# A change to a kernel

A Trainium2 kernel in raw Bass. Each change is traced through the code before it is run; then its result is given, and at the end why.

## The inputs

From the reference program:

~~~python
kernel_name = 'mk_adaln_d1_jaxref_r4_6c6e47'
_drawn_inputs = setup_inputs
def setup_inputs(seed: int=0):
    np.random.seed(seed)
    _w = jnp.asarray
    def _L0_attn_setup():
        import jax, jax.numpy as jnp
        import numpy as np
        D_MODEL = 256
        N_HEADS = 16
        HEAD_DIM = D_MODEL // N_HEADS
        NEG_INF = jnp.float32(-1e+30)
        def _alibi_causal_mask(S, dtype):
            q = jnp.arange(S)[:, None]
            k = jnp.arange(S)[None, :]
            return jnp.where(k <= q, -(q - k).astype(dtype), NEG_INF)
        key = jax.random.key(seed)
        ks = jax.random.split(key, 5)
        B, S, D = (4, 512, D_MODEL)
        scale = 1.0 / np.sqrt(D)
        x = jax.random.normal(ks[0], (B, S, D), dtype=jnp.float32)
        w_qkv = jax.random.normal(ks[1], (3 * D, D), dtype=jnp.float32) * scale
        b_qkv = jnp.zeros((3 * D,), dtype=jnp.float32)
        w_out = jax.random.normal(ks[2], (D, D), dtype=jnp.float32) * scale
        b_out = jnp.zeros((D,), dtype=jnp.float32)
        return {'x': x, 'w_qkv': w_qkv, 'b_qkv': b_qkv, 'w_out': w_out, 'b_out': b_out}
    _L0_attn_in = _L0_attn_setup()
    def _L0_ffn_setup():
        import jax, jax.numpy as jnp
        import numpy as np
        TOP_P = 0.3
        key = jax.random.key(seed)
        k1, k2, k3, k4 = jax.random.split(key, 4)
        B, S, D, H, E = (4, 1024, 256, 256, 8)
        x = jax.random.normal(k1, (B, S, D), dtype=jnp.float32)
        gate_W = jax.random.normal(k2, (E, D), dtype=jnp.float32) / np.float32(np.sqrt(D))
        expert_W = jax.random.normal(k3, (E, H, D), dtype=jnp.float32) / np.float32(np.sqrt(D))
        out_W = jax.random.normal(k4, (D, H), dtype=jnp.float32) / np.float32(np.sqrt(H))
        return {'x': x, 'gate_W': gate_W, 'expert_W': expert_W, 'out_W': out_W}
    _L0_ffn_in = _L0_ffn_setup()
    _L0_c = _w((lambda *s: np.random.randn(*s).astype(np.float32) * 0.05)(32, 256))
    _L0_wmod = _w((lambda *s: np.random.randn(*s).astype(np.float32) * 0.05)(256, 6 * 256) * 256 ** (-0.5))
    _d = {'L0_attn_x': _L0_attn_in['x'], 'L0_attn_w_qkv': _L0_attn_in['w_qkv'], 'L0_attn_b_qkv': _L0_attn_in['b_qkv'], 'L0_attn_w_out': _L0_attn_in['w_out'], 'L0_attn_b_out': _L0_attn_in['b_out'], 'L0_ffn_gate_W': _L0_ffn_in['gate_W'], 'L0_ffn_expert_W': _L0_ffn_in['expert_W'], 'L0_ffn_out_W': _L0_ffn_in['out_W'], 'L0_c': _L0_c, 'L0_wmod': _L0_wmod}
    _x0 = _d['L0_attn_x']
    _d['L0_attn_x'] = jax.random.normal(jax.random.fold_in(jax.random.key(seed), 1), (32, 512, 256), dtype=_x0.dtype)
    del _x0
    return _d
def setup_inputs(seed=0):
    import zlib
    import numpy as np
    out = dict(_drawn_inputs(seed))
    spreads = {'L0_attn_b_qkv': (0.0, 0.294), 'L0_attn_b_out': (0.0, 0.32)}
    factors = {}
    for name, (base, spread) in spreads.items():
        noise = np.random.default_rng([zlib.crc32(name.encode()), seed]).standard_normal(out[name].shape)
        drawn = base * np.exp(spread * noise) if base else spread * noise
        out[name] = jnp.asarray(drawn.astype(out[name].dtype))
    for name, factor in factors.items():
        out[name] = (out[name] * factor).astype(out[name].dtype)
    return out
~~~

## The kernel

This version passes the check below. Parts that the changes do not touch are left out, as marked.

~~~python
from contextlib import ExitStack
import numpy as np
import concourse.bass as bass
from concourse import mybir
F32 = mybir.dt.float32
F16 = mybir.dt.float16
BF16 = mybir.dt.bfloat16
ALU = mybir.AluOpType
ACT = mybir.ActivationFunctionType
AX = mybir.AxisListType
P = 128
WS = 16.0
# ... lines 13 to 17 left out
PE_AT = {
# ... lines 19 to 22 left out
    4: [(0, "qk", 0, 1), (0, "qk", 1, 1), (1, "t2", 0, -2)],
    5: [(1, "t2", 1, -2), (1, "v", 0, 1)],
    6: [(0, "mt", 2, 0), (2, "gate", 0, -2)],
    7: [(0, "pv", 0, 0), (3, "qk", 2, 1), (3, "moe", 0, -2)],
    8: [(3, "mt", 3, 0)],
    9: [(0, "qk", 3, 1), (3, "moe", 1, -2)],
    10: [],
    11: [(0, "pv", 1, 0), (3, "moe", 2, -2)],
    12: [],
    13: [(0, "moe", 3, -2)],
    14: [(0, "v", 1, 1), (0, "mt", 0, 1)],
    15: [(0, "pv", 2, 0)],
}
BANK = {("ta", 0): 1, ("ta", 1): 0, ("mt", 1): 1, ("qk", 0): 1, ("qk", 1): 0, ("t2", 0): 1, ("t2", 1): 0,
        ("mt", 2): 0, ("v", 0): 1, ("gate", 0): 0, ("qk", 2): 0, ("moe", 0): 1, ("mt", 3): 0, ("qk", 3): 1,
        ("moe", 1): 0, ("moe", 2): 0, ("moe", 3): 1, ("mt", 0): 1, ("v", 1): 0, ("out", 0): 0, ("out", 1): 0,
        ("pv", 0): 1, ("pv", 1): 1, ("pv", 2): 0, ("pv", 3): 1}
ACT_AT = {
# ... lines 41 to 43 left out
    4: [(0, "qk_hi", 0, 1), (0, "qk_hi", 1, 1), (1, "hf_c", 0, -2), (1, "hh_c", 0, -2), (2, "hf_c", 1, -2),
# ... lines 45 to 56 left out
DVE_AT = {
# ... lines 58 to 60 left out
    4: [(0, "qk_lo", 0, 1), (1, "qk_lo", 1, 1), (1, "invert", 0, -1)],
    5: [(0, "rmax", 2, 0)],
    6: [(1, "gate_max", 0, -2), (3, "gate_rest", 0, -2)],
    7: [(3, "bn_a", 0, 2), (3, "bn_a", 1, 2), (3, "rmax", 3, 0)],
    8: [(0, "qk_lo", 2, 1), (0, "zs", 0, -2)],
    10: [(0, "qk_lo", 3, 1), (1, "bn_a", 2, 2), (2, "zs", 1, -2), (2, "bn_a", 3, 2)],
    11: [(0, "ag_a", 0, 2)],
    12: [(3, "zs", 2, -2)],
    13: [(1, "zs", 3, -2), (1, "rmax", 0, 1)],
}
POOL_AT = {
# ... lines 72 to 74 left out
    1: [(0, "finish", 1, -1), (0, "x1", 0, 0), (0, "x1", 1, 0), (0, "spread", 0, 2), (0, "spread", 1, 2)],
    6: [(0, "spread", 2, 2)],
}
SP_AT = {
# ... lines 79 to 81 left out
    1: [(0, "load_stack", 2, 2), (0, "load_aug", 0, 2), (0, "store_ou", 1, 1), (0, "store_res", 0, -1),
        (0, "store_ou", 2, 1), (0, "load_gb", 0, 0), (0, "load_stack", 3, 2), (0, "load_ga", 0, 1),
        (0, "load_aug", 1, 2), (0, "store_ou", 3, 1)],
# ... lines 85 to 93 stand in the diff
ST_ROWS = 50
STACK_DMAS = 4
NEG = -1e30
def build(nc, x, w_qkv, b_qkv, w_out, b_out, gate_w, expert_w, out_w, cond, wmod,
          ident_d, mask_d, kaug_d, qaug_d, out):
    NB, S, D = x.shape
    H, HD = 16, 16
    QT = S // P
    DC = D // P
    E = gate_w.shape[0]
    HP = H // 2
    assert (S, D, QT, DC) == (512, 256, 4, 2) and E == 8
    ctx = ExitStack()
    with ctx:
        def sb(name, shape, dt):
            return ctx.enter_context(nc.sbuf_tensor(name, shape, dt))
        def sem(name):
            return ctx.enter_context(nc.semaphore(name))
        def dram(name, shape, dt):
            return nc.dram_tensor(name, shape, dt, kind="Internal").ap()
        ps = ctx.enter_context(nc.psum_tensor("ps", [P, 8, 512], F32))
        ST, MX, MISC = 0, 3, 6
# ... lines 116 to 121 left out
        moe_hi = sb("moe_hi", [P, DC, 2 * D], F16)
        moe_lo = sb("moe_lo", [P, DC, 2 * D], F16)
        gw_hi = sb("gw_hi", [P, DC, E], F16)
        gw_lo = sb("gw_lo", [P, DC, E], F16)
        bqk = sb("bqk", [P, 4], F32)
        bv = sb("bv", [P, DC], F32)
        modT = sb("modT", [P, NB, 8], F32)
# ... lines 129 to 160 left out
        x1 = sb("x1", [P, QT, D], F32)
        xn_c = sb("xn_c", [P, QT, D], F32)
# ... lines 163 to 167 left out
        hf_c = sb("hf_c", [P, DC, S], F32)
# ... lines 169 to 171 left out
        gsub = sb("gsub", [P, QT, E], F32)
        gexp = sb("gexp", [P, QT, E], F32)
        gsum = sb("gsum", [P, QT], F32)
        grec = sb("grec", [P, QT], F32)
        gp = sb("gp", [P, QT, E], F32)
        gtop = sb("gtop", [P, QT, E], F32)
# ... lines 178 to 181 left out
        zs = sb("zs", [P, QT, D], F32)
        zg = sb("zg", [P, QT, D], F32)
        res = sb("res", [P, QT, D], F32)
# ... lines 185 to 187 left out
        def lend(rows, *dims):
            size = int(np.prod(dims))
            got = spare[0:rows, taken[0]:taken[0] + size]
            taken[0] += size
            if len(dims) == 2:
                got = got.rearrange("p (a b) -> p a b", a=dims[0])
# ... lines 194 to 207 stand in the diff
        qk_d = dram("qk_d", [2, 2, P, 3, S], F16)
        ou_d = dram("ou_d", [4 * P, S], F32)
        rz_d = dram("rz_d", [H, S], F32)
        rows_d = dram("rows_d", [NB, 3 * D], F32)
        block = ctx.enter_context(nc.Block())
        s = {}
        def sm(name):
# ... lines 215 to 221 stand in the diff
                     "stack_loaded2", "stack_loaded3", "mxt_ready",
                     "v_ready", "v_evicted", "va_ready", "mx_ready", "mx_read", "mt_ready", "nm_ready",
                     "aug_loaded", "st_ready", "exp_done", "pv_done", "ou_ready", "ou_stored",
# ... lines 225 to 230 left out
        def wait(eng, name, value):
            if value > 0:
                eng.wait_ge(s[name], value)
        READ = {"ta": ("hha_ready", 2), "qk": ("qk_lo", 4), "mt": ("nm_ready", 4), "t2": ("hhc_ready", 2),
                "gate": ("gate_step", 8), "moe": ("zs_ready", 4), "v": ("v_evicted", 2), "out": ("ot_ready", 2),
                "pv": ("ou_ready", 4)}
        def live(b):
            return 0 <= b < NB
        def iterations(eng, one, first=-2):
# ... lines 240 to 250 stand in the diff
        def before(name, n, b):
            at = [k for k, x in enumerate(SIDE) if x[1:3] == (name, n)][0]
            i = b - SIDE[at][3]
# ... lines 254 to 260 stand in the diff
            return (i + 1, t - 8) if t >= 8 else (i, t + 8)
        CHUNK = [[(0, 0, 1), (1, 1, 1), (2, 2, 1), (3, 3, 1)], [(0, 1, 3), (2, 3, 1)], [(1, 2, 2)]]
        PCOL = {0: 4 * P, 1: 8 * P, 2: 7 * P}
        BLOCKS = [4, 4, 2]
        MX_AT = [(0, 5), (11, 1), (7, 1)]
# ... lines 266 to 272 left out
        def _(sp):
            def ld(name, dst, src, **kw):
                sp.dma_start(dst, src, **kw).then_inc(s[name], 16)
            ld("ld_c", c_nat, cond)
            ld("ld_c", ident[:], ident_d)
            sp.dma_start(xa[:], x[0].rearrange("(t p) d -> p t d", p=P)).then_inc(s["xa_loaded"], 16)
            wm = wmod.rearrange("(k p) n -> p k n", p=P)
            ld("ld_m", wm_nat[:, :, 0:2 * D], wm[:, :, 0:2 * D])
# ... lines 281 to 298 stand in the diff
                sp.dma_start(xa[:], x[b].rearrange("(t p) d -> p t d", p=P)).then_inc(s["xa_loaded"], 16)
            def store_qk(b, n):
                wait(sp, "qk_lo", b * 4 + n + 1)
                for g in (n // 2 * 2, n // 2 * 2 + 1):
                    wait(sp, f"stack_loaded{g}", b * STACK_DMAS * 16)
                both = 1 - n % 2
                sp.dma_start(qk_d[n % 2, n // 2, :, both:both + 2, :], qk_st[:, n % 2]).then_inc(
                    s[f"qk_stored{n}"], 16)
                sp.dma_start(qk_d[n % 2, n // 2, :, 2 * (n % 2), :], qk_st[:, n % 2, 0]).then_inc(s[f"qk_stored{n}"], 16)
            def load_stack(b, g):
                c, at = g // 2, 64 * (g % 2)
# ... lines 310 to 314 left out
                src = qk_d[:, c, at:at + 64].rearrange("k (a j r) l t -> k a j (r l) t", a=2, j=2)
                for j in range(2):
                    rows = slice(HALF * j, HALF * j + PARTS)
                    sp.dma_start(qs[rows, pr, :], src[0, :, j].rearrange("a r t -> r a t")).then_inc(done, 16)
                    sp.dma_start(kz[rows, pr, :], src[1, :, j].rearrange("a r t -> r a t")).then_inc(done, 16)
# ... lines 320 to 333 left out
            def load_o(b, _):
                wait(sp, "ou_stored", (b + 1) * 64)
                wait(sp, "om_ready", b * 2)
                src = ou_d.rearrange("(h r) t -> r h t", r=32)[0:HD]
# ... lines 338 to 342 left out
            def load_rz(b, _):
                wait(sp, "rz_stored", (b + 1) * 16)
                wait(sp, "om_ready", b * 2)
                src = rz_d.rearrange("(o h) t -> o h t", o=1).broadcast_to([HD, H, S])
                sp.dma_start(rz[:].rearrange("p c t -> p (c t)"), src).then_inc(s["rz_loaded"], 16)
            def load_c(b, _):
# ... lines 349 to 354 stand in the diff
                sp.dma_start(ga_bc[:], src).then_inc(s["ga_loaded"], 16)
            def load_gb(b, _):
                wait(sp, "zg_ready", b * 2)
                wait(sp, "rows_stored", 16)
                sp.dma_start(gb_bc[:], rows_d[b:b + 1, 2 * D:3 * D].broadcast_to([P, D])).then_inc(
                    s["gb_loaded"], 16)
            def store_res(b, _):
                wait(sp, "res_ready", (b + 1) * 2)
                sp.dma_start(out[b].rearrange("(t p) d -> p t d", p=P), res[:]).then_inc(s["res_stored"], 16)
            steps = dict(load_stack=load_stack, store_ou=store_ou, load_gb=load_gb, load_aug=load_aug, load_c=load_c,
                         store_qk=store_qk, load_a=load_a, load_z=load_z, load_o=load_o, load_ga=load_ga, store_rz=store_rz,
# ... lines 366 to 374 stand in the diff
        @block.tensor
        def _(pe):
            mm = nc.tensor.matmul
            def turn(n, src, rows=P):
                return nc.tensor.transpose(ps[:, n // 4, (n % 4) * P:(n % 4) * P + rows], src, ident[0:rows, 0:rows])
            pe.wait_ge(s["ld_c"], C_LOADS * 16)
            pe.wait_ge(s["set_dve"], SILU)
            for c in range(DC):
                x_ = turn(22 + c, c_silu[:, c * P:(c + 1) * P], NB)
            x_.then_inc(s["set_pe"], 1)
            def modulation(bank, first, parts):
                for n, part in enumerate(parts):
                    for c in range(DC):
                        for k in range(DC):
                            col = part * D + c * P
                            x_ = mm(ps[:, bank, (2 * n + c) * NB:(2 * n + c + 1) * NB], wm_nat[:, k, col:col + P],
                                    c_silu_t[:, k, :], start=(k == 0), stop=(k == DC - 1))
                x_.then_inc(s["set_pe"], 1)
            pe.wait_ge(s["ld_m"], 16)
            pe.wait_ge(s["set_dve"], SILU_T)
            modulation(5, 0, (1, 0))
            pe.wait_ge(s["ld_q"], Q_LOADS * 16)
            for n in range(12):
                x_ = turn(n, wq_nat[:, n % 6, n // 6 * P:(n // 6 + 1) * P])
                if n % 4 == 3:
                    x_.then_inc(s["set_pe"], 1)
            def modulation_b():
                pe.wait_ge(s["ld_w"], W_LOADS * 16)
# ... lines 403 to 428 stand in the diff
                    x_ = mm(dst, a, b, start=(n == 0), stop=(n == len(pairs) - 1))
                return x_
            def to(name, n, b):
# ... lines 432 to 440 stand in the diff
                for t in range(QT):
                    x_ = nc.tensor.transpose(dst[:, t * P:(t + 1) * P], xn_a[:, t, n * P:(n + 1) * P], ident[:])
                x_.then_inc(s["ta_ready"], 1)
            def t2(b, n):
                dst = to("t2", n, b)
                wait(pe, "xnc_ready", (b + 1) * QT)
                for t in range(QT):
# ... lines 448 to 453 stand in the diff
                w = slice(col, col + P)
                pairs = []
                for c in range(DC):
                    pairs += [(wqkv_hi[:, c, w], hh_a[:, c, :]), (wqkv_hi[:, c, w], hl_a[:, c, :]),
# ... lines 458 to 463 stand in the diff
                    t = slice((2 * n + u) * P, (2 * n + u + 1) * P)
                    pairs = []
# ... lines 466 to 468 left out
                    x_ = products(dst[:, u * D:(u + 1) * D], pairs)
                x_.then_inc(s["v_ready"], 1)
            def mt(b, n):
                dst = to("mt", n, b)
                wait(pe, "mxt_ready", b * 4 + n + 1)
                nc.tensor.transpose(dst[0:16, 0:P], mxt[:, n, :], ident[:]).then_inc(s["mt_ready"], 1)
            def out_(b, n):
                dst = to("out", n, b)
                wait(pe, "ol_ready", (b + 1) * 2)
                for u in range(2):
# ... lines 479 to 483 left out
                    x_ = products(dst[:, u * D:(u + 1) * D], pairs)
                x_.then_inc(s["out_ready"], 1)
            def gate(b, _):
                dst = to("gate", 0, b)
                wait(pe, "hlc_ready", (b + 1) * 2)
                for u in range(QT):
# ... lines 490 to 492 left out
                        pairs += [(hh_c[:, c, t], gw_hi[:, c, :]), (hh_c[:, c, t], gw_lo[:, c, :]),
                                  (hl_c[:, c, t], gw_hi[:, c, :])]
# ... lines 495 to 500 stand in the diff
                pairs = []
                for c in range(DC):
                    pairs += [(hh_c[:, c, t], moe_hi[:, c, :]), (hh_c[:, c, t], moe_lo[:, c, :]),
                              (hl_c[:, c, t], moe_hi[:, c, :])]
                products(dst, pairs).then_inc(s["moe_ready"], 1)
            def score(b, h, n, m):
                rows = slice(HALF * (h % 2), HALF * (h % 2) + ST_ROWS)
                half = slice(HALF * (h % 2), HALF * (h % 2) + HALF)
                bank = ps[:, ST + n, :]
                if n == 0 and m < 2:
                    x_ = mm(bank.rearrange("p (t k) -> p t k", t=QT)[:, :, HALF * m:HALF * m + HALF], mask_key(2 + m)[half],
                            EYE[half].rearrange("p (t k) -> p t k", t=QT), start=(m == 0), stop=False)
                else:
                    kt, qt, w = CHUNK[n][m - 2 if n == 0 else m]
                    col = sum(c[2] for c in CHUNK[n][:m - 2 if n == 0 else m]) * P
                    x_ = mm(bank[:, col:col + w * P], kz[rows, h // 2, kt * P:(kt + 1) * P],
                            qs[rows, h // 2, qt * P:(qt + w) * P], start=(n > 0), stop=(n > 0 or m == 5))
                if m == (MOVES[n] if n < 2 else 1) - 1:
                    x_.then_inc(s["st_ready"], 1)
            def row_score(b, pos, h, n, m):
                rows = slice(HALF * (h % 2), HALF * (h % 2) + MX_ROWS)
                half = slice(HALF * (h % 2), HALF * (h % 2) + HALF)
                bank = ps[:, MX + n, :]
                if n == 0 and m < 2:
                    x_ = mm(bank.rearrange("p (t k) -> p t k", t=QT)[:, :, HALF * m:HALF * m + HALF], mask_key(m)[half],
                            EYE[half].rearrange("p (t k) -> p t k", t=QT), start=(m == 0), stop=False)
                else:
                    qt, kt, w, col = ROWS_AT[n][m - 2 if n == 0 else m]
                    x_ = mm(bank[:, col * P:(col + w) * P], qs[rows, h // 2, qt * P:(qt + 1) * P],
                            kz[rows, h // 2, kt * P:(kt + w) * P], start=(n > 0), stop=(n > 0 or m == 5))
                if m == MOVES[n] - 1:
                    x_.then_inc(s["mx_ready"], 1)
            def both(i, t, n):
                bm, pos = max_at(i, t)
                hm = pos ^ 1
                if live(i):
# ... lines 537 to 539 left out
                if live(bm):
                    if pos % 4 == 0 and n == 0:
                        wait(pe, f"stack_loaded{pos // 4}", (bm + 1) * STACK_DMAS * 16)
                    wait(pe, "mx_read", bm * 48 + 3 * pos + n - 2)
                for m in range(MOVES[n]):
                    if live(i) and not (n == 2 and m == 1):
                        score(i, t, n, m)
                    if live(bm):
                        row_score(bm, pos, hm, n, m)
            def weigh(b, g):
                dst = to("pv", g, b)
                wait(pe, "exp_done", b * 48 + 12 * (g + 1))
                wait(pe, "va_ready", b * 4 + g + 1)
                for kt in range(QT):
                    w = (QT - 1 - kt) * P
                    for j in range(4):
                        h = 4 * g + j
                        x_ = mm(dst[32 * j:32 * j + 32, kt * P:(kt + 1) * P], va[:, kt, h, :],
                                prob[:, h % 8, kt * P:(kt + 1) * P], start=(kt == 0), stop=(kt == QT - 1))
                    if w:
                        for j in range(4):
                            h = 4 * g + j
# ... lines 562 to 585 stand in the diff
            act.wait_ge(s["ld_c"], C_LOADS * 16)
            nc.scalar.activation(c_exp, c_nat, ACT.Exp, scale=-1.0).then_inc(s["set_act"], 1)
            act.wait_ge(s["set_ready"], 2)
            act.wait_ge(s["set_dve"], MOD_A)
            def exp(b, h, n):
# ... lines 591 to 593 left out
                at, w = [(0, 512), (512, 512), (1024, 256)][n]
                nc.scalar.activation(prob[:, h % 8, at:at + w], ps[:, ST + n, 0:w], ACT.Exp,
                                     scale=1.0 / FS).then_inc(s["exp_done"], 1)
            def turned(name, ready, mod, hf, hh, hf_sem, hh_sem, hl_sem, users):
                def full(b, n):
                    wait(act, ready, b * 2 + n + 1)
                    wait(act, hl_sem, b * 2)
                    nc.scalar.activation(hf[:, n, :], ps[:, MISC + BANK[name, n], :], ACT.Identity,
                                         bias=modT[:, b, mod + 2 + n:mod + 3 + n],
                                         scale=modT[:, b, mod + n:mod + n + 1]).then_inc(s[hf_sem], 1)
                def high(b, n):
                    wait(act, ready, b * 2 + n + 1)
                    for user, per in users:
                        wait(act, user, b * per)
                    nc.scalar.activation(hh[:, n, :], ps[:, MISC + BANK[name, n], :], ACT.Identity,
                                         bias=modT[:, b, mod + 2 + n:mod + 3 + n],
# ... lines 610 to 615 stand in the diff
                    wait(act, f"qk_stored{n - 2}", (b + 1) * 32)
                else:
                    wait(act, f"qk_stored{n + 2}", b * 32)
                nc.scalar.activation(qk_st[:, k, 0, :], ps[:, MISC + BANK["qk", n], :], ACT.Identity,
                                     bias=bqk[:, 2 * k + n // 2:2 * k + n // 2 + 1]).then_inc(s["qk_hi"], 1)
            def vst_(b, n):
                wait(act, "v_ready", b * 2 + n + 1)
                wait(act, "va_ready", b * 4)
                nc.scalar.activation(vst[:, 2 * n:2 * n + 2, :],
                                     ps[:, MISC + BANK["v", n], :].rearrange("p (u d) -> p u d", u=2),
                                     ACT.Copy, scale=1.0 / WS).then_inc(s["v_evicted"], 1)
            def negm_(b, n):
                wait(act, "mt_ready", b * 4 + n + 1)
                wait(act, "aug_loaded", (b * 4 + n) * 16)
                nc.scalar.activation(negm[:], ps[0:16, MISC + BANK["mt", n], 0:P], ACT.Copy,
                                     scale=-1.0 / FS).then_inc(s["nm_ready"], 1)
            def z0_(b, n):
# ... lines 633 to 635 left out
                nc.scalar.activation(z0[:, n, :], ps[:, MISC + BANK["moe", n], 0:D], ACT.Copy,
                                     scale=scl[:, 0, n:n + 1]).then_inc(s["z0_ready"], 1)
            def sums_out(b, g):
# ... lines 639 to 641 left out
                nc.scalar.activation(ou[:, g, :], ps[:, MISC + BANK["pv", g], :], ACT.Copy).then_inc(s["ou_ready"], 1)
# ... lines 643 to 646 left out
            def o_hi(b, c):
                wait(act, "om_ready", b * 2 + c + 1)
                wait(act, "out_ready", b * 2)
                wait(act, "ol_ready", b * 2)
# ... lines 651 to 660 stand in the diff
            hf_c_, hh_c_ = turned("t2", "t2_ready", 4, hf_c, hh_c, "hfc_ready", "hhc_ready", "hlc_ready",
                                  [("moe_ready", 4), ("gate_ready", 1)])
            steps = dict(hf_a=hf_a_, hh_a=hh_a_, hf_c=hf_c_, hh_c=hh_c_, qk_hi=qk_hi, vst=vst_, negm=negm_, z0=z0_,
# ... lines 664 to 666 left out
        def _(dve):
            v = nc.vector
            k = [0]
            def step(ins):
                k[0] += 1
                ins.then_inc(s["set_dve"], 1)
                dve.wait_ge(s["set_dve"], k[0])
# ... lines 674 to 679 left out
            def aggregate(st, mv, ve, nm, names, norm, rs):
                s_st, s_ag, s_rdy = names
                def whole(b, _):
# ... lines 683 to 688 left out
                    v.tensor_scalar(ve[:], mv[:, :, 1], EPS, None, ALU.add).then_inc(s[s_rdy], 1)
                    v.tensor_scalar(nm[:], mv[:, :, 0], -1.0, None, ALU.mult).then_inc(s[s_rdy], 1)
                return whole
            def qk_lo(b, n):
                wait(dve, "qk_hi", b * 4 + n + 1)
                kk = n % 2
                v.scalar_tensor_tensor(qk_st[:, kk, 1, :], ps[:, MISC + BANK["qk", n], :],
                                       bqk[:, 2 * kk + n // 2:2 * kk + n // 2 + 1], qk_st[:, kk, 0, :], ALU.add,
                                       ALU.subtract).then_inc(s["qk_lo"], 1)
            def ot_(b, n):
# ... lines 699 to 701 left out
                v.tensor_tensor(ot[:, 2 * n:2 * n + 2, :], ps[:, MISC + BANK["out", n], :].rearrange("p (u d) -> p u d", u=2),
                                ga_bc[:, 0:1, :].broadcast_to([P, 2, D]), ALU.mult).then_inc(s["ot_ready"], 1)
            def zs_(b, n):
                wait(dve, "z0_ready", b * 4 + n + 1)
                wait(dve, "zg_ready", b * 2)
                v.scalar_tensor_tensor(zs[:, n, :], ps[:, MISC + BANK["moe", n], D:2 * D], scl[:, 1, n:n + 1], z0[:, n, :],
                                       ALU.mult, ALU.add).then_inc(s["zs_ready"], 1)
            def did(b, m):
                wait(dve, "gate_step", b * 8 + m)
            def spread8(a):
                return a[:].rearrange("p (t o) -> p t o", o=1).broadcast_to([P, QT, E])
            def gate_max(b, _):
                lg = ps[:, MISC + BANK["gate", 0], 0:QT * E].rearrange("p (t e) -> p t e", t=QT)
# ... lines 715 to 718 left out
            def gate_sum(b, _):
                wait(dve, "gate_exp", b + 1)
                v.tensor_reduce(gsum[:], gexp[:], AX.X, ALU.add).then_inc(s["gate_step"], 1)
# ... lines 722 to 728 left out
            def gate_count(b, _):
                did(b, 6)
                v.tensor_reduce(gcnt[:], gtop[:], AX.X, ALU.add).then_inc(s["gate_step"], 1)
                did(b, 7)
                v.tensor_scalar(gcnt0[:], gcnt[:], -1.0 / WS, float(E) / WS, ALU.mult, ALU.add).then_inc(s["gate_step"], 1)
# ... lines 734 to 740 left out
            def gate_rest(b, _):
# ... lines 742 to 745 left out
            def maxima(b, pos, n):
                g, h = pos // 4, pos ^ 1
                at = (h % 2) * 2 + h % 4 // 2
                wait(dve, "mx_ready", b * 48 + 3 * pos + n + 1)
                bank = ps[:, MX + n, 0:BLOCKS[n] * P]
                first, apart = MX_AT[n]
                v.tensor_reduce(mxp[:, g % 2, at, first:first + apart * (BLOCKS[n] - 1) + 1:apart],
                                bank.rearrange("p (m k) -> p m k", k=P), AX.X, ALU.max).then_inc(s["mx_read"], 1)
# ... lines 754 to 762 left out
            steps = dict(
                bn_a=stats(xa, st_a, "xa_loaded", 16, "lna_stats", "xna_ready"),
                bn_c=stats(x1, st_c, "x1_ready", 2, "lnc_stats", "xnc_ready"),
                ag_a=aggregate(st_a, mv_a, ve_a, nm_a, ("lna_stats", "lna_aggr", "lna_ready"), "xna_ready", "rsa_ready"),
                ag_c=aggregate(st_c, mv_c, ve_c, nm_c, ("lnc_stats", "lnc_aggr", "lnc_ready"), "xnc_ready", "rsc_ready"),
                qk_lo=qk_lo, ot=ot_, zs=zs_, gate_max=gate_max, gate_rest=gate_rest, gate_sum=gate_sum, gate_p=gate_p,
                gate_count=gate_count, gate_scale=gate_scale, invert=invert, rmax=rows_max)
            dve.wait_ge(s["ld_c"], C_LOADS * 16)
            dve.wait_ge(s["set_act"], 1)
            step(v.tensor_scalar(c_exp, c_exp, 1.0, None, ALU.add))
            step(v.reciprocal(c_exp, c_exp))
            step(v.tensor_tensor(c_silu, c_exp, c_nat, ALU.mult))
            assert k[0] == SILU
            dve.wait_ge(s["set_pe"], PE_SILU_T)
            flat = ps[:].rearrange("p a b -> p (a b)")
            for c in range(DC):
                step(v.tensor_copy(c_silu_t[:, c, :], flat[:, (22 + c) * P:(22 + c) * P + NB]))
            assert k[0] == SILU_T
            for t in range(QT):
                steps["bn_a"](0, t)
            steps["ag_a"](0, 0)
            def mods(bank, first):
                for n in range(2):
                    src = ps[:, bank, 2 * n * NB:2 * (n + 1) * NB].rearrange("p (c b) -> p c b", c=2)
                    at = first + 2 * n
                    step(v.tensor_scalar(modT[:, :, at:at + 2].rearrange("p b c -> p c b"), src,
                                         1.0 if n % 2 == 0 else 0.0, None, ALU.add))
            def split(hi, lo, src):
                step(v.tensor_scalar(hi, src, WS, None, ALU.mult))
                step(v.scalar_tensor_tensor(lo, src, WS, hi, ALU.mult, ALU.subtract))
            dve.wait_ge(s["set_pe"], PE_MOD_A)
            mods(5, 0)
            assert k[0] == MOD_A
            for n in range(3):
                dve.wait_ge(s["set_pe"], PE_QKV + n + 1)
                at = slice(n * 512, (n + 1) * 512)
                split(wqkv_hi[:].rearrange("p c n -> p (c n)")[:, at], wqkv_lo[:].rearrange("p c n -> p (c n)")[:, at],
                      ps[:, n, :])
            assert k[0] == WQKV
            dve.wait_ge(s["ld_q"], Q_LOADS * 16)
            step(v.tensor_scalar(bqk[:], b_raw, WS, None, ALU.mult))
            step(v.tensor_copy(mk[:], m_nat))
            assert k[0] == FIRST
            dve.wait_ge(s["set_ready"], 2)
            def mods_b():
                dve.wait_ge(s["set_pe"], PE_MOD_B)
                mods(3, 4)
                assert k[0] == MOD_B
                dve.wait_ge(s["ld_w"], W_LOADS * 16)
                for u in range(DC):
                    step(v.tensor_copy(wo_p[:, u, :].rearrange("p (c r a) -> p c r a", c=DC, r=HD),
                                       wo_nat[:, u, :].rearrange("p (a c r) -> p c r a", c=DC, r=HD)))
                assert k[0] == WO_P
            def split_weights():
                dve.wait_ge(s["set_pe"], PE_TURNED)
                split(wo_hi[:].rearrange("p c n -> p (c n)"), wo_lo[:].rearrange("p c n -> p (c n)"), ps[:, 0, :])
                step(v.tensor_copy(wo_f.rearrange("p c n -> p (c n)"), ps[:, 0, :]))
# ... lines 820 to 829 stand in the diff
                step(v.tensor_scalar(g_abs, g_abs, 0.25, None, ALU.max))
                step(v.tensor_tensor(g_abs, g_abs, g_sgn, ALU.mult))
# ... lines 832 to 856 stand in the diff
            q = nc.gpsimd
            def norm(b, xt, xn, ve, nm, rs, ready, rs_sem, xn_sem, turned_sem):
# ... lines 859 to 862 left out
                for t in range(QT):
                    q.tensor_scalar(xn[:, t, :], xt[:, t, :], nm[:, t:t + 1], rs[:, t:t + 1], ALU.add,
# ... lines 865 to 872 left out
            def spread(b, g):
                wait(pool, "v_evicted", (b + 1) * 2)
                wait(pool, "pv_done", b * 4 - (3 - g))
                q.tensor_scalar(va[:, :, 4 * g:4 * g + 4, 0:HD],
                                vst[:, :, 64 * g:64 * g + 64].rearrange("p t (h d) -> p t h d", h=4),
                                1.0, 0.0, ALU.mult, ALU.add).then_inc(s["va_ready"], 1)
# ... lines 879 to 888 left out
            def add_bias(b, _):
# ... lines 890 to 892 left out
                q.tensor_tensor(xg[:], xc[:], ga_bc[:, 1:2, :].broadcast_to([P, QT, D]), ALU.add).then_inc(s["xg_ready"], 1)
            def residual(b, n):
# ... lines 895 to 899 left out
                q.tensor_tensor(x1[:, 2 * n:2 * n + 2, :], ot[:, 2 * n:2 * n + 2, :], xg[:, 2 * n:2 * n + 2, :],
                                ALU.add).then_inc(s["x1_ready"], 1)
            def finish(b, n):
# ... lines 903 to 906 left out
                q.tensor_tensor(zg[:, t, :], zs[:, t, :], gb_bc[:].rearrange("p (o d) -> p o d", o=1).broadcast_to([P, 2, D]),
# ... lines 908 to 910 left out
                q.tensor_tensor(res[:, t, :], zg[:, t, :], x1[:, t, :], ALU.add).then_inc(s["res_ready"], 1)
            def one(i):
                for t in range(SLOTS):
                    play(i, t, POOL_AT, steps)
            steps = dict(
                norm_a=lambda b, _: norm(b, xa, xn_a, ve_a, nm_a, rs_a, "lna_ready", "rsa_ready", "xna_ready", "ta_ready"),
                norm_c=lambda b, _: norm(b, x1, xn_c, ve_c, nm_c, rs_c, "lnc_ready", "rsc_ready", "xnc_ready", "t2_ready"),
                hl_a=lo_part("hfa_ready", "hha_ready", "hla_ready", hf_a, hh_a, hl_a, [("v_ready", 2), ("qk_ready", 4)]),
                hl_c=lo_part("hfc_ready", "hhc_ready", "hlc_ready", hf_c, hh_c, hl_c, [("moe_ready", 4), ("gate_ready", 1)]),
                spread=spread, om=normalise, ol=o_lo, xg=add_bias, x1=residual, finish=finish)
            q.memset(neg_half[:], -0.5).then_inc(s["set_ready"], 1)
            pool.wait_ge(s["set_ready"], 1)
            steps["norm_a"](0, 0)
            q.memset(va[:], 1.0)
            q.memset(mxp[:], -3e38).then_inc(s["set_ready"], 1)
            pool.wait_ge(s["set_ready"], 2)
# ... lines 927 to 929 left out
def constants():
    at = np.arange(P)
# ... lines 932 to 953 left out
~~~

## The check

Each version is built for the chip and then run in the instruction-level simulator with its race detector on. The run must end, and the outputs must be finite and agree with the reference within bounds. A version can fail by a data race, a semaphore race, a deadlock, NaN or inf, wrong values, a read of memory that it has not written, or a refusal by the build. The simulator fills memory that was never written with NaN and refuses most reads of bytes that still belong to an earlier tile.

## Change 1, to the kernel above

~~~diff
--- before.py
+++ after.py
@@ -85,9 +85,10 @@
     2: [(0, "load_z", 0, 1), (0, "load_o", 0, 1)],
     3: [(0, "load_c", 0, 2), (0, "store_rz", 0, 1)],
 }
-C_LOADS, Q_LOADS, W_LOADS = 2, 3, 8
-SILU, SILU_T, MOD_A, WQKV, FIRST, MOD_B, WO_P, WEIGHTS, GAIN, ROWS = 3, 5, 7, 13, 15, 17, 19, 28, 35, 41
-PE_SILU_T, PE_MOD_A, PE_QKV, PE_MOD_B, PE_TURNED, PE_MOE = 1, 2, 2, 6, 7, 8
+C_LOADS, Q_LOADS, W_LOADS, X_LOADS = 2, 3, 4, 7
+SILU, SILU_T, MOD_A, WQKV, FIRST, MOD_B, WO_P, WEIGHTS, GAIN, ROWS = 3, 5, 7, 13, 15, 17, 19, 27, 35, 41
+LATE = {("gate", 0): GAIN, ("moe", 0): GAIN + 2, ("moe", 1): GAIN + 4, ("moe", 2): ROWS}
+PE_SILU_T, PE_MOD_A, PE_QKV, PE_MOD_B, PE_TURNED, PE_LATE = 1, 2, 2, 6, 7, 7
 HALF = 64
 PARTS = 48
 MX_ROWS = 49
@@ -194,14 +195,23 @@
             if len(dims) == 3:
                 got = got.rearrange("p (a b c) -> p a b c", a=dims[0], b=dims[1])
             return got
+        def rows_of(buf, rows, first, *dims):
+            got = buf[:].rearrange("p a b -> p (a b)")[0:rows, first:first + int(np.prod(dims))]
+            if len(dims) == 2:
+                got = got.rearrange("p (a b) -> p a b", a=dims[0])
+            if len(dims) == 3:
+                got = got.rearrange("p (a b c) -> p a b c", a=dims[0], b=dims[1])
+            return got
         wq_nat, wo_nat, ow_nat = lend(P, 6, D), lend(P, DC, D), lend(P, DC, D)
-        ex_nat, g_nat, c_nat = lend(P, 2, DC, D), lend(E, D), lend(NB, D)
-        wm_nat, b_raw, bo_bc = lend(P, DC, 6 * D), lend(P, 4), lend(NB, D)
-        c_exp, c_silu, c_silu_t = lend(NB, D), lend(NB, D), lend(P, DC, NB)
-        g_sgn, g_abs = lend(NB, 2 * D), lend(NB, 2 * D)
-        mrow = res[:].rearrange("p a b -> p (a b)")[0:NB, 0:3 * D]
+        g_nat, c_nat, wm_nat, b_raw = lend(E, D), lend(NB, D), lend(P, DC, 5 * D), lend(P, 4)
+        c_exp, c_silu = lend(NB, D), lend(NB, D)
+        ex_nat = rows_of(zg, P, 0, 2, DC, D)
+        wg_nat = rows_of(x1, P, 0, DC, 2, D)
+        mrow = rows_of(res, NB, 0, 3 * D)
+        c_silu_t, bv_rep = rows_of(xn_c, P, 0, DC, NB), rows_of(xn_c, P, 64, DC, NB)
+        bo_bc, g_sgn = rows_of(xn_c, NB, 128, D), rows_of(xn_c, NB, 384, 2 * D)
+        g_abs = rows_of(hf_c, NB, 0, 2 * D)
         wo_p = oc[:, 0, :].rearrange("p (k d) -> p k d", k=DC)
-        bv_rep = lend(P, DC, NB)
         wo_f = zs[:, 2:4, :]
         m_nat = om[:].rearrange("p a b -> p (a b)")[:, 0:4 * P + 4 * HALF]
         ow_t = zs[:, 0:2, :]
@@ -215,7 +225,7 @@
             if name not in s:
                 s[name] = sem(name)
             return s[name]
-        for name in ("ld_c", "ld_m", "ld_q", "ld_w", "set_dve", "set_pe", "set_act", "set_ready", "rows_stored", "kaug_loaded",
+        for name in ("ld_c", "ld_m", "ld_q", "ld_w", "ld_x", "set_dve", "set_pe", "set_act", "set_ready", "rows_stored", "kaug_loaded",
                      "xa_loaded", "lna_stats", "lna_aggr", "lna_ready", "rsa_ready", "xna_ready",
                      "ta_ready", "hfa_ready", "hha_ready", "hla_ready", "qk_ready", "qk_hi", "qk_lo",
                      "qk_stored0", "qk_stored1", "qk_stored2", "qk_stored3", "stack_loaded0", "stack_loaded1",
@@ -240,11 +250,13 @@
             for i in range(first, NB + 2):
                 one(i)
         early = ("load_a", "bn_a", "ag_a", "norm_a")
-        def play(i, t, table, steps, part=None):
+        def play(i, t, table, steps, part=None, late={}):
             for place in range(4):
                 for at, name, n, off in table.get(t, []):
                     if at == place and live(i + off) and not (name in early and i + off == 0):
                         steps[name](i + off, n)
+                    elif at == place and i + off == -2 and (name, n) in late:
+                        late[name, n]()
                 if part is not None and place < 3:
                     part(i, t, place)
         SIDE = [(t, name, n, off) for t in range(SLOTS) for at, name, n, off in sorted(PE_AT.get(t, []), key=lambda x: x[0])]
@@ -254,7 +266,7 @@
             for back in range(1, 3 * len(SIDE)):
                 laps, k = divmod(at - back, len(SIDE))
                 _, other, m, off = SIDE[k]
-                if BANK[other, m] == BANK[name, n] and live(i + off + laps):
+                if BANK[other, m] == BANK[name, n] and (live(i + off + laps) or i + off + laps == -2 and (other, m) in LATE):
                     return other, m, i + off + laps
             return None
         def max_at(i, t):
@@ -281,18 +293,20 @@
             ld("ld_q", wq_nat, w_qkv.rearrange("(k p) d -> p k d", p=P))
             ld("ld_q", b_raw, b_qkv[0:2 * D].rearrange("(c p) -> p c", p=P), allow_slow_non_contiguous=True)
             ld("ld_q", m_nat, mask_d)
-            ld("ld_w", wm_nat[:, :, 2 * D:6 * D], wm[:, :, 2 * D:6 * D])
+            ld("ld_w", wm_nat[:, :, 3 * D:5 * D], wm[:, :, 3 * D:5 * D])
             ld("ld_w", wo_nat, w_out.rearrange("(k p) d -> p k d", p=P))
             ld("ld_w", ow_nat, out_w.rearrange("(k p) d -> p k d", p=P))
-            for e in range(2):
-                ld("ld_w", ex_nat[:, e], expert_w[e].rearrange("(k p) d -> p k d", p=P))
             ld("ld_w", g_nat, gate_w)
-            ld("ld_w", bo_bc, b_out.rearrange("(o d) -> o d", o=1).broadcast_to([NB, D]))
-            ld("ld_w", bv[:], b_qkv[2 * D:3 * D].rearrange("(a c r) -> r a c", c=DC, r=HD), allow_slow_non_contiguous=True)
             for j in range(2):
                 at = HALF * j + PARTS
                 sp.dma_start(kz[at:at + 2, :, :], kaug_d).then_inc(s["kaug_loaded"], 16)
                 sp.dma_start(qs[at:at + 1, :, :], qaug_d).then_inc(s["kaug_loaded"], 16)
+            for n, part in enumerate((2, 5)):
+                ld("ld_x", wg_nat[:, :, n, :], wm[:, :, part * D:(part + 1) * D])
+            for e in range(2):
+                ld("ld_x", ex_nat[:, e], expert_w[e].rearrange("(k p) d -> p k d", p=P))
+            ld("ld_x", bo_bc, b_out.rearrange("(o d) -> o d", o=1).broadcast_to([NB, D]))
+            ld("ld_x", bv[:], b_qkv[2 * D:3 * D].rearrange("(a c r) -> r a c", c=DC, r=HD), allow_slow_non_contiguous=True)
             sp.wait_ge(s["kaug_loaded"], 64)
             def load_a(b, _):
                 wait(sp, "xna_ready", b * QT)
@@ -349,6 +363,9 @@
                 wait(sp, "xg_ready", b)
                 sp.dma_start(xc[:], x[b].rearrange("(t p) d -> p t d", p=P)).then_inc(s["xc_loaded"], 16)
             def load_ga(b, _):
+                if b == 0:
+                    wait(sp, "set_dve", ROWS)
+                    sp.dma_start(rows_d, mrow).then_inc(s["rows_stored"], 16)
                 wait(sp, "ot_ready", b * 2)
                 wait(sp, "rows_stored", 16)
                 src = rows_d[b:b + 1, 0:2 * D].rearrange("o (k d) -> o k d", k=2).broadcast_to([P, 2, D])
@@ -366,9 +383,6 @@
                          load_rz=load_rz, store_res=store_res)
             def one(i):
                 for t in range(SLOTS):
-                    if (i, t) == (-1, 0):
-                        wait(sp, "set_dve", ROWS)
-                        sp.dma_start(rows_d, mrow).then_inc(s["rows_stored"], 16)
                     play(i, t, SP_AT, steps)
             iterations(sp, one)
             wait(sp, "res_stored", NB * 16)
@@ -403,26 +417,12 @@
                 modulation(3, 2, (4, 3))
             def turn_weights():
                 pe.wait_ge(s["set_dve"], WO_P)
-                for n, part in enumerate((2, 5)):
-                    for k in range(DC):
-                        mm(ps[0:NB, 2, n * D:(n + 1) * D], c_silu_t[:, k, :],
-                           wm_nat[:, k, part * D:(part + 1) * D], start=(k == 0), stop=(k == DC - 1))
                 for c in range(DC):
                     for k in range(DC):
                         turn(c * 2 + k, wo_p[:, k, c * P:(c + 1) * P])
                         turn(4 + c * 2 + k, ow_nat[:, k, c * P:(c + 1) * P])
                 for c in range(DC):
                     x_ = turn(16 + c, g_nat[:, c * P:(c + 1) * P], E)
-                x_.then_inc(s["set_pe"], 1)
-            def experts():
-                pe.wait_ge(s["set_dve"], GAIN)
-                for c in range(DC):
-                    for e in range(2):
-                        for k in range(DC):
-                            mm(ps[:, ST + c, e * D:(e + 1) * D], ex_nat[:, e, k, c * P:(c + 1) * P],
-                               ow_t[:, k, :], start=(k == 0), stop=(k == DC - 1))
-                for c in range(DC):
-                    x_ = mm(ps[0:NB, ST + 2, 0:D], bv_rep[:, c, :], wo_f[:, c, :], start=(c == 0), stop=(c == DC - 1))
                 x_.then_inc(s["set_pe"], 1)
             def products(dst, pairs):
                 for n, (a, b) in enumerate(pairs):
@@ -432,9 +432,35 @@
                 prev = before(name, n, b)
                 if prev is not None:
                     pname, pn, pb = prev
+                    if pb == -2:
+                        wait(pe, "set_dve", LATE[pname, pn])
+                        return ps[:, MISC + BANK[name, n], :]
                     rd, per = READ[pname]
                     wait(pe, rd, pb * per + (2 if pname == "gate" else pn + 1))
                 return ps[:, MISC + BANK[name, n], :]
+            def gate_rows():
+                dst = to("gate", 0, -2)
+                pe.wait_ge(s["ld_x"], X_LOADS * 16)
+                for n in range(2):
+                    for k in range(DC):
+                        x_ = mm(dst[0:NB, n * D:(n + 1) * D], c_silu_t[:, k, :], wg_nat[:, k, n, :], start=(k == 0),
+                                stop=(k == DC - 1))
+                x_.then_inc(s["set_pe"], 1)
+            def experts(c):
+                dst = to("moe", c, -2)
+                for e in range(2):
+                    for k in range(DC):
+                        x_ = mm(dst[:, e * D:(e + 1) * D], ex_nat[:, e, k, c * P:(c + 1) * P], ow_t[:, k, :],
+                                start=(k == 0), stop=(k == DC - 1))
+                x_.then_inc(s["set_pe"], 1)
+            def bias_row():
+                dst = to("moe", 2, -2)
+                pe.wait_ge(s["set_dve"], GAIN)
+                for c in range(DC):
+                    x_ = mm(dst[0:NB, 0:D], bv_rep[:, c, :], wo_f[:, c, :], start=(c == 0), stop=(c == DC - 1))
+                x_.then_inc(s["set_pe"], 1)
+            late = {("gate", 0): gate_rows, ("moe", 0): lambda: experts(0), ("moe", 1): lambda: experts(1),
+                    ("moe", 2): bias_row}
             def ta(b, n):
                 dst = to("ta", n, b)
                 wait(pe, "xna_ready", (b + 1) * QT)
@@ -448,6 +474,8 @@
                     x_ = nc.tensor.transpose(dst[:, t * P:(t + 1) * P], xn_c[:, t, n * P:(n + 1) * P], ident[:])
                 x_.then_inc(s["t2_ready"], 1)
             def qk(b, n):
+                if (b, n) == (0, 0):
+                    pe.wait_ge(s["set_dve"], WQKV)
                 dst = to("qk", n, b)
                 wait(pe, "hla_ready", (b + 1) * 2)
                 col = (n % 2) * D + (n // 2) * P
@@ -458,6 +486,8 @@
                               (wqkv_lo[:, c, w], hh_a[:, c, :])]
                 products(dst, pairs).then_inc(s["qk_ready"], 1)
             def v_(b, n):
+                if (b, n) == (0, 0):
+                    pe.wait_ge(s["set_dve"], WQKV)
                 dst = to("v", n, b)
                 wait(pe, "hla_ready", (b + 1) * 2)
                 for u in range(2):
@@ -495,6 +525,8 @@
                     x_ = products(dst[:, u * E:(u + 1) * E], pairs)
                 x_.then_inc(s["gate_ready"], 1)
             def moe(b, n):
+                if (b, n) == (0, 0):
+                    pe.wait_ge(s["set_dve"], ROWS)
                 dst = to("moe", n, b)
                 wait(pe, "hlc_ready", (b + 1) * 2)
                 t = slice(n * P, (n + 1) * P)
@@ -562,24 +594,20 @@
                             mm(dst[32 * j:32 * j + 32, (kt + 1) * P:S], va[:, kt, h, :],
                                prob[:, h % 8, PCOL[kt]:PCOL[kt] + w], start=False, stop=False)
                 x_.then_inc(s["pv_done"], 1)
-            steps = dict(ta=ta, t2=t2, qk=qk, v=v_, mt=mt, out=out_, gate=gate, moe=moe, pv=weigh)
+            def qk_first(b, n):
+                if (b, n) == (0, 0):
+                    modulation_b()
+                qk(b, n)
+                if (b, n) == (0, 1):
+                    turn_weights()
+            steps = dict(ta=ta, t2=t2, qk=qk_first, v=v_, mt=mt, out=out_, gate=gate, moe=moe, pv=weigh)
             def one(i):
-                if i == 0:
-                    pe.wait_ge(s["set_dve"], ROWS)
                 for t in range(SLOTS):
-                    if (i, t) == (-1, 3):
-                        modulation_b()
-                    if (i, t) == (-1, 4):
-                        pe.wait_ge(s["set_dve"], WQKV)
-                    if (i, t) == (-1, 5):
-                        turn_weights()
                     if (i, t) == (-1, 8):
                         pe.wait_ge(s["set_dve"], WEIGHTS)
                         pe.wait_ge(s["set_ready"], 2)
                         pe.wait_ge(s["kaug_loaded"], 64)
-                    if (i, t) == (-1, 11):
-                        experts()
-                    play(i, t, PE_AT, steps, both)
+                    play(i, t, PE_AT, steps, both, late)
             iterations(pe, one)
         @block.scalar
         def _(act):
@@ -610,6 +638,8 @@
                                          scale=modT[:, b, mod + n:mod + n + 1]).then_inc(s[hh_sem], 1)
                 return full, high
             def qk_hi(b, n):
+                if (b, n) == (0, 0):
+                    act.wait_ge(s["set_dve"], FIRST)
                 wait(act, "qk_ready", b * 4 + n + 1)
                 k = n % 2
                 if n >= 2:
@@ -651,10 +681,8 @@
                 nc.scalar.activation(oh[:, c, :], om[:, c, :], ACT.Copy).then_inc(s["oh_ready"], 1)
             def one(i):
                 if i == 0:
-                    act.wait_ge(s["set_dve"], ROWS)
+                    act.wait_ge(s["set_dve"], WEIGHTS)
                 for t in range(SLOTS):
-                    if (i, t) == (-1, 4):
-                        act.wait_ge(s["set_dve"], FIRST)
                     play(i, t, ACT_AT, steps, lambda i, t, n: live(i) and exp(i, t, n))
             hf_a_, hh_a_ = turned("ta", "ta_ready", 0, hf_a, hh_a, "hfa_ready", "hha_ready", "hla_ready",
                                   [("v_ready", 2), ("qk_ready", 4)])
@@ -820,10 +848,12 @@
                 step(v.tensor_copy(ow_t.rearrange("p c n -> p (c n)"), ps[:, 1, :]))
                 for c in range(DC):
                     split(gw_hi[:, c, :], gw_lo[:, c, :], ps[:, 4, c * P:c * P + E])
-                step(v.tensor_copy(bv_rep, bv[:].rearrange("p (c o) -> p c o", o=1).broadcast_to([P, DC, NB])))
                 assert k[0] == WEIGHTS
             def gains():
-                g = ps[0:NB, 2, :]
+                dve.wait_ge(s["ld_x"], X_LOADS * 16)
+                step(v.tensor_copy(bv_rep, bv[:].rearrange("p (c o) -> p c o", o=1).broadcast_to([P, DC, NB])))
+                dve.wait_ge(s["set_pe"], PE_LATE + 1)
+                g = ps[0:NB, MISC + BANK["gate", 0], :]
                 step(v.tensor_scalar(g_sgn, g, 0.0, 2.0, ALU.is_ge, ALU.mult))
                 step(v.tensor_scalar(g_sgn, g_sgn, -1.0, None, ALU.add))
                 step(v.tensor_tensor(g_abs, g, g_sgn, ALU.mult))
@@ -832,25 +862,28 @@
                 step(v.tensor_scalar(mrow[:, 0:D], g_abs[:, 0:D], 1.0 / WS, None, ALU.mult))
                 step(v.tensor_copy(mrow[:, 2 * D:3 * D], g_abs[:, D:2 * D]))
                 assert k[0] == GAIN
-            def split_experts():
-                dve.wait_ge(s["set_pe"], PE_MOE)
-                for c in range(DC):
-                    split(moe_hi[:, c, :], moe_lo[:, c, :], ps[:, ST + c, :])
-                step(v.tensor_tensor(bo_bc, ps[0:NB, ST + 2, 0:D], bo_bc, ALU.add))
+            def split_experts(c):
+                dve.wait_ge(s["set_pe"], PE_LATE + 2 + c)
+                split(moe_hi[:, c, :], moe_lo[:, c, :], ps[:, MISC + BANK["moe", c], :])
+                assert k[0] == LATE["moe", c]
+            def gate_bias():
+                dve.wait_ge(s["set_pe"], PE_LATE + 4)
+                step(v.tensor_tensor(bo_bc, ps[0:NB, MISC + BANK["moe", 2], 0:D], bo_bc, ALU.add))
                 step(v.tensor_tensor(mrow[:, D:2 * D], g_abs[:, 0:D], bo_bc, ALU.mult))
                 assert k[0] == ROWS
+            late = {("gate_rest", 0): gains, ("zs", 0): lambda: split_experts(0), ("zs", 1): lambda: split_experts(1),
+                    ("zs", 2): gate_bias}
+            def qk_lo_first(b, n):
+                if (b, n) == (0, 0):
+                    mods_b()
+                qk_lo(b, n)
+                if (b, n) == (0, 1):
+                    split_weights()
+            steps["qk_lo"] = qk_lo_first
             def one(i):
                 for t in range(SLOTS):
-                    if (i, t) == (-1, 4):
-                        mods_b()
-                    if (i, t) == (-1, 5):
-                        split_weights()
-                    if (i, t) == (-1, 9):
-                        gains()
-                    if (i, t) == (-1, 13):
-                        split_experts()
                     bm, pos = max_at(i, t)
-                    play(i, t, DVE_AT, steps, lambda i, t, n: live(bm) and maxima(bm, pos, n))
+                    play(i, t, DVE_AT, steps, lambda i, t, n: live(bm) and maxima(bm, pos, n), late)
             iterations(dve, one)
         @block.gpsimd
         def _(pool):
~~~

### Trace

1. The hunks, in order.
- Constants: `W_LOADS` goes from 8 to 4 and `X_LOADS = 7` is new. `WEIGHTS` becomes 27, and `LATE` and `PE_LATE = 7` are new.
- Buffers: `wm_nat` shrinks to 5*D. `ex_nat` goes into `zg`, `wg_nat` into `x1`, `mrow` stays in `res`. `c_silu_t`, `bv_rep`, `bo_bc`, `g_sgn` go into `xn_c`, and `g_abs` into `hf_c`.
- Semaphores: `ld_x` is added.
- `play` and `before`: late callbacks run where the label is -2.
- SP: the loads are split into `ld_w` and `ld_x`, and the store of `mrow` moves into `load_ga` for b == 0.
- PE: `gate_rows`, `experts(c)` and `bias_row` use MISC banks 6 and 7. `modulation_b` and `turn_weights` hang on `qk`, and waits move into `qk`, `v_` and `moe`.
- ACT: FIRST moves into `qk_hi`, and ROWS becomes WEIGHTS.
- DVE: `bv_rep` moves into `gains`, the expert split is per c, `gate_bias` is new, and `mods_b` and `split_weights` hang on `qk_lo`.

2. Sizes of the new views. `zg` and `x1` hold 4*256 = 1024 floats per partition. `ex_nat` needs 2*2*256 = 1024 and `wg_nat` needs 2*2*256 = 1024. In `xn_c`, with NB = 32, the ranges are 0-64, 64-128, 128-384 and 384-896, disjoint and below 1024. `g_abs` is 512 of the 1024 in `hf_c`. The lent total falls from 9092 to 1536+1024+512+2560+4+512 = 6148 floats, so `spare` still holds it.

3. Does the smaller `wm_nat` still cover its readers? `modulation(5, 0, (1, 0))` reads columns 0 to 2D, loaded under `ld_m`. `modulation(3, 2, (4, 3))` reads 3D to 5D, loaded by `ld("ld_w", wm_nat[:, :, 3 * D:5 * D], ...)`. Parts 2 and 5 are now in `wg_nat`. Columns 2D:3D have no reader.

4. DVE step counts. From `WO_P` = 19, `split_weights` makes 2 + 1 + 1 + 4 = 8 steps, giving 27 = WEIGHTS. `gains` makes 1 for `bv_rep` and the old 7 (35 - 28), giving 35 = GAIN. The two expert splits give 37 and 39, matching `GAIN + 2` and `GAIN + 4`. `gate_bias` adds 2, giving 41 = ROWS. The asserts hold.

5. `set_pe` counts. Silu turn 1, first modulation 2, the twelve turns 5, `modulation_b` 6, `turn_weights` 7. Then `gate_rows` gives 8 = `PE_LATE + 1`, experts 9 and 10 = `PE_LATE + 2 + c`, and the bias row 11 = `PE_LATE + 4`. These match.

6. When do the late callbacks run? `("gate", 0)` has offset -2 in slot 6, so label -2 falls at i = 0. `moe` 0, 1 and 2 follow in slots 7, 9 and 11 of i = 0. On DVE they are at `gate_rest` in slot 6 and `zs` in slots 8, 10 and 12. The orders agree on both engines.

7. Can the start at i = -1 lock? PE at `qk(0,0)` waits `ld_w` for 4*16 = 64. The `ld_w` loads are the `wm` part, `wo_nat`, `ow_nat` and `g_nat`, four, so 64 is reached. PE then increments `set_pe` to 6, DVE `mods_b` waits 6 and goes to `WO_P`. PE issues `qk(0,0)` and `qk(0,1)` before `turn_weights` waits `WO_P`, and DVE needs only those two and ACT for `qk_lo(0,0)` and `qk_lo(0,1)`. ACT's FIRST = 15 is reached before `mods_b`. No cycle there.

8. PSUM reuse at i = -1. `modulation_b` writes bank 3. `turn_weights` writes banks 0, 1 and 4, whose earlier readers on DVE finished at WQKV = 13, below the wait for 19. PE's later wait for WEIGHTS in slot 8 covers DVE's reads of them before scores start.

9. The waits around `ld_x`. PE in `gate_rows`: `pe.wait_ge(s["ld_x"], X_LOADS * 16)`. DVE in `gains`: `dve.wait_ge(s["ld_x"], X_LOADS * 16)`. With `X_LOADS` = 7 both need 112. Which lines increment it? `for n, part in enumerate((2, 5))` gives 2, `for e in range(2)` gives 2, `bo_bc` gives 1 and `bv` gives 1. That is 6, and `ld` does `.then_inc(s[name], 16)`, so the semaphore ends at 96.

10. Could a seventh load be unseen? The name `ld_x` is new in this diff, so only added lines can increment it, and the diff adds exactly those calls. The other constants confirm the convention: `C_LOADS` = 2 for two `ld_c` loads, `Q_LOADS` = 3 for `wq_nat`, `b_raw` and `m_nat`, and the old 8 for `wm`, `wo`, `ow`, two experts, `g_nat`, `bo_bc` and `bv`. Could one DMA add more than 16? The Trainium skill's page on DMA says that a DMA counts up to its full 16 whatever number of engines takes part, so 96 is the ceiling.

11. What stops? At i = 0, slot 6, PE blocks for ever at `ld_x >= 112`, and DVE blocks on the same value in its own slot 6. `gate_rows` never issues, `out` of b = 0 is never reached, `res_ready` never rises, and SP's wait on stored results cannot be met.

12. Does anything fail earlier? `norm_c` and `residual` write `xn_c` and `x1` only once batch 0's `ot` is done, which is behind the blocked instructions. The `ld_x` DMAs touch `x1`, `zg`, `xn_c` and `bv`, with `c_silu_t` in columns 0-64 and `bo_bc` in 128-384, disjoint. ACT's wait for WEIGHTS lets `exp` start at i = 0, when PE_TURNED and the `gw` splits have ended all reads of the lent buffers. `mrow` would be stored only after ROWS. No earlier race shows in the printed lines.

13. Weighing: the counts for DVE and PE and the new aliases hold. The `ld_x` wait asks for seven loads where six are issued, on every schedule. The forecast is a hang at the first late block, with PE and DVE both waiting for 112 while the semaphore stays at 96.

Verdict before the run: it deadlocks (chance of passing: 3 in 100).

### Result

The version deadlocked.

~~~text
DeadlockException: Deadlock detected!
simulate(): machine quiescent with 27 timeline(s) still parked — deadlock:
  Core 0: PE is stuck at I-3571 (Matmult, kernel.py:446): ld_x (Sem104) is 96 and must be >= 112. Everything found on this core that
~~~

## Trying a fix

Step 9 found this fault. The message parks the PE `Matmult` of `gate_rows` on `ld_x`: 96 is six loads of 16, and 112 is `X_LOADS * 16`. The rest is cut. The constant must be 6; it serves PE's wait and DVE's wait in `gains` alike.

~~~diff
--- before.py
+++ after.py
@@ -86,5 +86,5 @@
     3: [(0, "load_c", 0, 2), (0, "store_rz", 0, 1)],
 }
-C_LOADS, Q_LOADS, W_LOADS, X_LOADS = 2, 3, 4, 7
+C_LOADS, Q_LOADS, W_LOADS, X_LOADS = 2, 3, 4, 6
 SILU, SILU_T, MOD_A, WQKV, FIRST, MOD_B, WO_P, WEIGHTS, GAIN, ROWS = 3, 5, 7, 13, 15, 17, 19, 27, 35, 41
 LATE = {("gate", 0): GAIN, ("moe", 0): GAIN + 2, ("moe", 1): GAIN + 4, ("moe", 2): ROWS}
~~~

With `X_LOADS` at 6 both waits ask for 96, which is reached only when all six loads have landed in full. No load is left uncounted. The late blocks then run for the first time, so a fault in the bank order, in the borrowed `x1`, `zg`, `xn_c` or `hf_c`, or in left-out lines could now show. The counts `GAIN` to `ROWS` and the bank waits hold as printed, so a pass is likely. Chance of passing: 86 in 100.

The patched version passed the check.

The run confirms that `X_LOADS = 6` clears the deadlock in the simulator and that both `ld_x` waits can then be met; the patched version was not run on a chip. The patch cures the fault: it still waits for all six loads, adds no order and gives up no part of the change. No other printed load constant disagrees with its loads. The late blocks, aliases and bank order passed together; no run tested them singly.

## Why change 1 failed

The rule is arithmetic in the code: a wait for at least a count must not exceed the sum of the increments that can reach its semaphore. Before the change, `W_LOADS` was 8 and eight `ld_w` loads matched it, and no `ld_x` existed. A chip would hang too, since the Trainium skill's page on debugging hangs lists unsatisfiable semaphore waits as a cause; no chip was run.

The trace in hindsight. The forecast was right, and by the real cause. Step 9 decided it, and step 10 excluded a hidden seventh load. Steps 11 and 13 are false in one point: they have DVE waiting for 112 as well.

The result confirms the PE block. The printed code puts DVE elsewhere. In slot 6 of i = 0, `play` on PE runs `gate_rows` at place 2, before `both` for n = 2, so the row scores for `pos` = 14, n = 2 are never issued. DVE runs `maxima` for that n at its own place 2, before `gate_rest` at place 3 would call `gains`. It therefore waits for `mx_ready` to reach 3*14 + 3 = 45 while PE can have raised it to 44 at most, and it does not reach its `ld_x` wait. Had the PE wait alone been repaired, `gains` would then have blocked on 112; the one constant mends both.

The remark in step 12 on lent buffers and `exp` rested partly on left-out lines, as what `spare` overlaps is not printed. The patched version passed with the same aliases and bank plan, which settles them for the simulator only.

To carry over. For each semaphore whose increments or waits a change touches, add up, with the loops unrolled, the increments that can come before a wait (here 16 for each `ld` call), and compare the total with the count that the wait asks for. A larger count can never be met; a smaller one may let the wait pass before all the work that it stands for is done.
